# A change to a kernel

A Trainium2 kernel in raw Bass. Each change is traced through the code before it is run; then its result is given, and at the end why.

## The inputs

The reference program's inputs, by name, type and shape:

~~~text
dense_ctx: float32 [512, 16]
ids: int32 [512, 32]
tbl_0: float32 [1250, 32]
tbl_1: float32 [12500, 32]
tbl_2: float32 [1250, 32]
tbl_3: float32 [1000, 32]
tbl_4: float32 [125000, 32]
tbl_5: float32 [1000, 32]
tbl_6: float32 [12500, 32]
tbl_7: float32 [1250, 32]
tbl_8: float32 [12500, 32]
tbl_9: float32 [12500, 32]
tbl_10: float32 [1000, 32]
tbl_11: float32 [1250, 32]
tbl_12: float32 [125000, 32]
tbl_13: float32 [12500, 32]
tbl_14: float32 [125000, 32]
tbl_15: float32 [1000, 32]
tbl_16: float32 [125000, 32]
tbl_17: float32 [1250, 32]
tbl_18: float32 [12500, 32]
tbl_19: float32 [125000, 32]
tbl_20: float32 [125000, 32]
tbl_21: float32 [12500, 32]
tbl_22: float32 [1000, 32]
tbl_23: float32 [1250, 32]
tbl_24: float32 [125000, 32]
tbl_25: float32 [1250, 32]
tbl_26: float32 [1250, 32]
tbl_27: float32 [1250, 32]
tbl_28: float32 [1250, 32]
tbl_29: float32 [1000, 32]
tbl_30: float32 [1000, 32]
tbl_31: float32 [1000, 32]
W_top1: float32 [272, 512]
b_top1: float32 [512]
W_top2: float32 [512, 256]
b_top2: float32 [256]
W_top3: float32 [256, 1]
L0_rec_filter_0: float32 [1, 1024, 128]
L0_rec_filter_1: float32 [1, 4096, 128]
~~~

## The kernel

This version passes the check below.

~~~python
from contextlib import ExitStack
import concourse.bass as bass
from concourse import mybir
ALU = mybir.AluOpType
ACT = mybir.ActivationFunctionType
F32 = mybir.dt.float32
F32R = mybir.dt.float32r
I32 = mybir.dt.int32
P = 128
def cin_tower(nc, dense_ctx, ids, tables, W_top1, b_top1, W_top2, b_top2, W_top3,
              filter_0, filter_1, eye, fold_scale, out):
    B, D_CTX = dense_ctx.shape
    F = ids.shape[1]
    D = tables[0].shape[1]
    N = filter_0.shape[2]
    H1 = W_top1.shape[1]
    H2 = W_top2.shape[1]
    BT = B // P
    DC = 4
    C = DC * P
    CPB = D // DC
    CHUNKS = BT * CPB
    ROWS = F + 16
    KT = 4
    TILES = DC * CHUNKS
    HB = C // N
    DQ = (4, 3, 4, 3)
    DQ_LAST = (3, 3, 3, 3)
    A_CHUNK, D_CHUNK = DC * F // HB - sum(DQ), sum(DQ)
    A_MOST = F // HB - min(DQ)
    LAG = 3
    RD, RA = 3, 2
    PR = 4
    EARLY = 3 * F // 4
    EARLY_NEXT = 22
    GATHER_CHUNKS = 20
    assert (F, D, N, B % P, DC) == (32, 32, 128, 0, 4)
    xt = nc.dram_tensor("xt_scratch", (CHUNKS, ROWS, C), F32).ap()
    w0_mm = nc.dram_tensor("w0_second_index_twice", (F, 2 * F, N), F32).ap()
    w0_hh = nc.dram_tensor("w0_first_index_twice", (2 * F, F, N), F32).ap()
    CH = ROWS * C
    with ExitStack() as ctx:
        def sb(name, shape, dt=F32):
            return ctx.enter_context(nc.sbuf_tensor(name, shape, dt))
        def psum(name, shape):
            return ctx.enter_context(nc.psum_tensor(name, shape, F32))
        def sem(name):
            return ctx.enter_context(nc.semaphore(name))
        acc0 = psum("acc0", [P, C])
        prod = psum("prod", [P, C])
        xm_ps = psum("xm_ps", [P, C])
        yd = psum("yd", [P, RD, C])
        ya = psum("ya", [P, RA, C])
        identity = sb("identity", [P, P])
        halves = sb("halves", [P, 1])
        idx = sb("idx", [P, BT, F], I32)
        emb = sb("emb", [P, BT, F * D])
        emb_sorted = sb("emb_sorted", [P, CPB, F * DC])
        xt_stage = sb("xt_stage", [P, CPB, P])
        xb = sb("xb", [P, KT, C])
        xm = sb("xm", [P, C])
        x16 = sb("x16", [3 * F, 2, C])
        hi = sb("hi", [P, 2, C], F32R)
        lo = sb("lo", [P, 2, C], F32R)
        small = sb("small", [3 * F, C])
        small_split = sb("small_split", [3 * F, C], F32R)
        prev_hi = sb("prev_hi", [P, 3, C], F32R)
        prev_lo = sb("prev_lo", [P, 3, C], F32R)
        w1_hi = sb("w1_hi", [P, F, N], F32R)
        w1_lo = sb("w1_lo", [P, F, N], F32R)
        scaled = sb("scaled", [P, PR, A_MOST * C])
        scaled_flat = scaled[:].rearrange("p r c -> p (r c)")
        w1_raw = scaled_flat[:, 0:F * N].rearrange("p (h n) -> p h n", h=F)
        w0_a, w0_b = (scaled_flat[:, F * N + KT * N * r:F * N + KT * N * (r + 1)].rearrange("p (t n) -> p t n", t=KT)
                      for r in range(2))
        w16 = scaled_flat[0:3 * F, (F + 2 * KT) * N:(F + 2 * KT + 1) * N]
        quarter = sb("quarter", [P, 2, C])
        part = sb("part", [P, PR, 2, N])
        acc = sb("acc", [P, 2, 2, N])
        w0_hi = sb("w0_hi", [P, KT, N], F32R)
        w0_lo = sb("w0_lo", [P, KT, N], F32R)
        w16_split = sb("w16_split", [3 * F, N], F32R)
        sum0 = sb("sum0", [P, 2, C])
        half_sum = sb("half_sum", [P, 2 * P])
        pooled0 = sb("pooled0", [P, BT, P])
        pooled1_b = sb("pooled1_b", [P, BT, P])
        pooled1 = sb("pooled1", [P, BT, P])
        ctx_in = sb("ctx_in", [P, BT, D_CTX])
        ctx_t = sb("ctx_t", [D_CTX, B])
        ctx_share = sb("ctx_share", [P, H1 // P, B])
        wt1_sb = sb("wt1_sb", [P, 2, H1])
        wt1_ctx = sb("wt1_ctx", [D_CTX, H1])
        wt2_sb = sb("wt2_sb", [P, H1 // P, H2])
        wt3_sb = sb("wt3_sb", [P, H2 // P])
        bt1_sb = sb("bt1_sb", [P, H1 // P])
        bt2_sb = sb("bt2_sb", [P, H2 // P])
        tower_ps = [prod[:], xm_ps[:], ya[:, 0, :], ya[:, 1, :]]
        h1 = scaled[:, 0, 0:4 * C].rearrange("p (q c) -> p q c", q=4)
        h1_sum = scaled[:, 1, 0:4 * C].rearrange("p (q c) -> p q c", q=4)
        h2 = xb[:, 0:H2 // P, :]
        y = small[0:1, :]
        ids_loaded = sem("ids_loaded")
        later_ids_loaded = sem("later_ids_loaded")
        consts_loaded = sem("consts_loaded")
        w0_doubled = sem("w0_doubled")
        w0_loaded = sem("w0_loaded")
        w1_loaded = sem("w1_loaded")
        tower_loaded = sem("tower_loaded")
        w0_folded = sem("w0_folded")
        w_hi_ready = sem("w_hi_ready")
        w_lo_ready = sem("w_lo_ready")
        gathered_first = sem("gathered_first")
        gathered = [sem(f"gathered_{t}") for t in range(BT)]
        sorted_d = sem("sorted_d")
        xt_first_written = sem("xt_first_written")
        xt_written = sem("xt_written")
        xm_loaded = sem("xm_loaded")
        xb_loaded = [sem(f"xb_loaded_{r}") for r in range(2)]
        x16_loaded = sem("x16_loaded")
        xm_in_psum = sem("xm_in_psum")
        product_ready = sem("product_ready")
        hi_ready = sem("hi_ready")
        lo_ready = sem("lo_ready")
        split_used = sem("split_used")
        small_ready = sem("small_ready")
        small_hi_ready = sem("small_hi_ready")
        small_lo_ready = sem("small_lo_ready")
        l0_done = sem("l0_done")
        prev_hi_ready = sem("prev_hi_ready")
        prev_lo_ready = sem("prev_lo_ready")
        summed0 = sem("summed0")
        a_ready = sem("a_ready")
        a_used = sem("a_used")
        d_ready = sem("d_ready")
        halved = [sem(f"halved_{r}") for r in range(PR)]
        quartered = sem("quartered")
        last_added = sem("last_added")
        part_ready = sem("part_ready")
        chained = sem("chained")
        summed1 = sem("summed1")
        folded0 = sem("folded0")
        pooled1_turned = sem("pooled1_turned")
        pooled1_ready = sem("pooled1_ready")
        ctx_turned = sem("ctx_turned")
        ctx_ready = sem("ctx_ready")
        ctx_mm = sem("ctx_mm")
        ctx_share_ready = sem("ctx_share_ready")
        tower_sum = sem("tower_sum")
        tower_mm = sem("tower_mm")
        tower_relu = sem("tower_relu")
        y_ready = sem("y_ready")
        y_written = sem("y_written")
        TURN_LEAD = 3
        TURNS = ((1, 2), (2, 2))
        SORT_PARTS = 4
        def turning(c):
            return c + TURN_LEAD in [bt * CPB for bt in range(1, BT)]
        def turns_before(c):
            return 2 * (1 + sum(1 for bt in range(1, BT) if bt * CPB - TURN_LEAD < c))
        def dq(tile):
            return DQ_LAST[tile % DC] if tile >= TILES - DC else DQ[tile % DC]
        def aq(tile):
            return F // HB - dq(tile)
        def a_number(c, q, j):
            n = turns_before(c) + A_CHUNK * c + sum(aq(DC * c + t) for t in range(q)) + j
            if turning(c):
                n += sum(1 for at in TURNS if at <= (q, j))
            return n
        def turn_number(bt, half_of):
            return half_of if bt == 0 else a_number(bt * CPB - TURN_LEAD, *TURNS[half_of]) - 1
        D_BANKS = [(tile, j) for tile in range(TILES) for j in range(dq(tile))]
        def d_number(tile, j):
            return sum(dq(t) for t in range(tile)) + j
        def chain_base(tile):
            return HB * d_number(tile, 0) + tile + 2 * (tile == TILES)
        def quarters(tile):
            return tile + sum(aq(t) - 4 for t in range(tile))
        def scale_of(tile, h):
            c, q = tile // DC, tile % DC
            at = h * D + DC * (c % CPB) + q
            return emb[:, c // CPB, at:at + 1]
        def dram(tensor, offset, dims):
            return bass.AP(tensor.tensor, offset, dims)
        block = ctx.enter_context(nc.Block())
        @block.sync
        def _(sp):
            sp.dma_start(idx[:, 0, :], ids[0:P, :]).then_inc(ids_loaded, 16)
            sp.dma_start(identity[:], eye).then_inc(consts_loaded, 16)
            sp.dma_start(halves[:], fold_scale).then_inc(consts_loaded, 16)
            sp.dma_start(ctx_in[:], dense_ctx.rearrange("(t p) f -> p t f", p=P)).then_inc(consts_loaded, 16)
            sp.dma_start(idx[:, 1:BT, :], ids[P:B, :].rearrange("(t p) f -> p t f", p=P)).then_inc(later_ids_loaded, 16)
            for h in range(0, F, HB):
                sp.dma_start(w1_raw[:, h:h + HB, :], dram(filter_1, h * N * N, [[N, P], [N * N, HB], [1, N]])).then_inc(
                    w1_loaded, 16)
            def write_xt(bt, start, stop, done=xt_written):
                at = (bt * CPB + start) * CH
                piece = xt_stage[:, start:stop, :]
                sp.dma_start(dram(xt, at, [[P, P], [CH, stop - start], [1, P]]), piece).then_inc(done, 16)
                sp.dma_start(dram(xt, at + F * C, [[P, 64], [CH, stop - start], [1, P]]), piece[0:64]).then_inc(done, 16)
            def load_xm(c):
                if c > 0:
                    sp.wait_ge(xm_in_psum, c)
                sp.dma_start(xm[:], dram(xt, c * CH, [[C, F], [0, 4], [1, C]])).then_inc(xm_loaded, 16)
            def load_xb(c, r):
                if c > 0:
                    sp.wait_ge(product_ready, KT * (c - 1) + 2 * r + 2)
                sp.dma_start(xb[:, 2 * r:2 * r + 2, :], dram(xt, c * CH + 2 * C * r, [[C, F], [KT * C, 4], [1, 2 * C]])
                             ).then_inc(xb_loaded[r], 16)
            def load_x16(c):
                if c > 0:
                    sp.wait_ge(small_ready, c)
                for s in range(2):
                    sp.dma_start(x16[:, s, :], dram(xt, c * CH + 16 * C * s, [[0, 3], [C, F], [1, C]])).then_inc(
                        x16_loaded, 16)
            def load_l0(c):
                load_xm(c)
                load_xb(c, 0)
                load_x16(c)
                load_xb(c, 1)
            sp.wait_ge(a_used, 1)
            write_xt(0, 0, 2, xt_first_written)
            sp.wait_ge(xt_first_written, 32)
            load_l0(0)
            load_l0(1)
            sp.wait_ge(a_used, 2)
            write_xt(0, 2, 4)
            write_xt(0, 4, CPB)
            sp.wait_ge(xt_written, 64)
            for c in range(2, CHUNKS):
                bt = c // CPB
                if c % CPB == 0:
                    sp.wait_ge(a_used, turn_number(bt, 1) + 1)
                    write_xt(bt, 0, 4)
                    write_xt(bt, 4, CPB)
                    sp.wait_ge(xt_written, 64 * (bt + 1))
                load_l0(c)
            sp.wait_ge(y_ready, 1)
            sp.dma_start(out.rearrange("b o -> o b"), y).then_inc(y_written, 16)
            sp.wait_ge(y_written, 16)
        @block.gpsimd
        def _(pool):
            def gather(bt, f, done):
                pool.indirect_dma_start(
                    emb[:, bt, D * f:D * (f + 1)], None, tables[f],
                    bass.IndirectOffsetOnAxis(ap=idx[:, bt, f:f + 1], axis=0)).then_inc(done, 16)
            pool.wait_ge(ids_loaded, 16)
            for f in range(EARLY):
                gather(0, f, gathered_first)
            for f in range(EARLY, F):
                gather(0, f, gathered[0])
            pool.wait_ge(later_ids_loaded, 16)
            for f in range(EARLY_NEXT):
                gather(1, f, gathered[1])
            def halve(tile):
                pool.wait_ge(a_used, a_number(tile // DC, tile % DC, 3) + 1)
                piece = scaled[:, tile % PR, :]
                pool.dma_start(piece[:, 0:2 * C], piece[:, 2 * C:4 * C], accum_op=ALU.add).then_inc(halved[tile % PR], 16)
            def sum_up(tile):
                piece, four = scaled[:, tile % PR, :], quarter[:, tile % 2, :]
                if tile > 1:
                    pool.wait_ge(part_ready, tile - 1)
                pool.wait_ge(halved[tile % PR], 16 * (tile // PR + 1))
                pool.tensor_tensor(four, piece[:, 0:C], piece[:, C:2 * C], ALU.add).then_inc(quartered, 1)
                pool.wait_ge(quartered, quarters(tile) + 1)
                if aq(tile) == 5:
                    pool.wait_ge(a_used, a_number(tile // DC, tile % DC, 4) + 1)
                    pool.tensor_tensor(four, four, piece[:, 4 * C:5 * C], ALU.add).then_inc(quartered, 1)
                    pool.wait_ge(quartered, quarters(tile) + 2)
                if tile >= PR:
                    pool.wait_ge(chained, chain_base(tile - PR) + 2)
                pool.tensor_tensor(part[:, tile % PR].rearrange("p i n -> p (i n)"), four[:, 0:2 * N], four[:, 2 * N:4 * N],
                                   ALU.add).then_inc(part_ready, 1)
            def sum_last():
                tile = TILES - 1
                piece, four = scaled[:, tile % PR, :], quarter[:, tile % 2, :]
                pool.wait_ge(part_ready, tile - 1)
                for j in range(1, aq(tile)):
                    pool.wait_ge(a_used, a_number(tile // DC, tile % DC, j) + 1)
                    before = piece[:, 0:C] if j == 1 else four
                    if j > 1:
                        pool.wait_ge(last_added, j - 1)
                    pool.tensor_tensor(four, before, piece[:, C * j:C * (j + 1)], ALU.add).then_inc(last_added, 1)
                    if j == 2:
                        sum_up(tile - 1)
                pool.wait_ge(last_added, aq(tile) - 1)
                pool.tensor_tensor(part[:, tile % PR].rearrange("p i n -> p (i n)"), four[:, 0:2 * N], four[:, 2 * N:4 * N],
                                   ALU.add).then_inc(part_ready, 1)
            def fold0(bt):
                pool.wait_ge(summed0, CPB * (bt + 1))
                pool.tensor_tensor(half_sum[:], sum0[:, bt % 2, 0:2 * P], sum0[:, bt % 2, 2 * P:C], ALU.add).then_inc(folded0, 1)
                pool.wait_ge(folded0, 2 * bt + 1)
                pool.tensor_tensor(pooled0[:, bt, :], half_sum[:, 0:P], half_sum[:, P:2 * P], ALU.add).then_inc(folded0, 1)
            def small_product(c):
                pool.wait_ge(x16_loaded, 32 * (c + 1))
                pool.wait_ge(small_lo_ready, c)
                pool.tensor_tensor(small[:], x16[:, 0, :], x16[:, 1, :], ALU.mult).then_inc(small_ready, 1)
            def small_low(c):
                pool.wait_ge(small_hi_ready, c + 1)
                low_third = small_split[0:F]
                pool.tensor_tensor(low_third, small[0:F], low_third.bitcast(F32), ALU.subtract).then_inc(small_lo_ready, 1)
            later = [(bt, f) for bt in range(1, BT) for f in range(F)][EARLY_NEXT:]
            per_tile = [len(later) * k // (DC * GATHER_CHUNKS) for k in range(DC * GATHER_CHUNKS + 1)]
            small_product(1)
            for c in range(CHUNKS):
                if c + 1 < CHUNKS:
                    small_low(c + 1)
                for q in range(DC):
                    if DC * c + q == TILES - 1:
                        sum_last()
                        continue
                    halve(DC * c + q)
                    if c + q > 0:
                        sum_up(DC * c + q - 1)
                    if c < GATHER_CHUNKS:
                        for bt, f in later[per_tile[DC * c + q]:per_tile[DC * c + q + 1]]:
                            gather(bt, f, gathered[bt])
                    if q == 1 and GATHER_CHUNKS <= c < CHUNKS - 2:
                        small_product(c + 2)
                    if q == 1 and c % CPB == CPB - 1:
                        fold0(c // CPB)
        @block.scalar
        def _(act):
            for r in range(2):
                act.dma_start(dram(w0_mm, r * F * N, [[2 * F * N, F], [1, F * N]]),
                              dram(filter_0, 0, [[F * N, F], [1, F * N]])).then_inc(w0_doubled, 16)
                act.dma_start(dram(w0_hh, r * F * F * N, [[F * N, F], [1, F * N]]),
                              dram(filter_0, 0, [[F * N, F], [1, F * N]])).then_inc(w0_doubled, 16)
            act.wait_ge(w0_doubled, 64)
            act.dma_start(w0_a, dram(w0_mm, 0, [[(2 * F + 1) * N, F], [KT * N, 4], [1, KT * N]])).then_inc(
                w0_loaded, 16)
            for t in range(KT):
                act.dma_start(w0_b[:, t, :], dram(w0_hh, t * F * N, [[(F + 1) * N, F], [KT * F * N, 4], [1, N]])
                              ).then_inc(w0_loaded, 16)
            for r in range(3):
                act.dma_start(w16[F * r:F * (r + 1)], dram(w0_mm, 16 * N, [[(2 * F + 1) * N, F], [1, N]])).then_inc(
                    w0_loaded, 16)
            act.dma_start(wt1_sb[:], W_top1[0:2 * P, :].rearrange("(t p) n -> p t n", p=P)).then_inc(tower_loaded, 16)
            act.dma_start(wt1_ctx[:], W_top1[2 * N:2 * N + D_CTX, :]).then_inc(tower_loaded, 16)
            act.dma_start(wt2_sb[:], W_top2.rearrange("(t p) n -> p t n", p=P)).then_inc(tower_loaded, 16)
            with nc.allow_non_contiguous_dma(reason="a few hundred words, once"):
                act.dma_start(wt3_sb[:], W_top3.rearrange("(t p) n -> p (t n)", p=P)).then_inc(tower_loaded, 16)
                act.dma_start(bt1_sb[:], b_top1.rearrange("(t p) -> p t", p=P)).then_inc(tower_loaded, 16)
                act.dma_start(bt2_sb[:], b_top2.rearrange("(t p) -> p t", p=P)).then_inc(tower_loaded, 16)
            act.wait_ge(w0_loaded, 16 * (KT + 4))
            act.activation(w16_split[:], w16, ACT.Copy).then_inc(w_hi_ready, 1)
            act.wait_ge(w0_folded, 2)
            act.activation(w0_hi[:], w0_a, ACT.Copy).then_inc(w_hi_ready, 1)
            act.wait_ge(ctx_turned, 1)
            act.activation(ctx_t[:], acc0[0:D_CTX, :], ACT.Copy).then_inc(ctx_ready, 1)
            act.wait_ge(w1_loaded, 16 * (F // HB))
            for s in range(2):
                act.activation(w1_hi[:, s * F // 2:(s + 1) * F // 2, :], w1_raw[:, s * F // 2:(s + 1) * F // 2, :],
                               ACT.Copy).then_inc(w_hi_ready, 1)
            def copy_ctx_share(q):
                act.wait_ge(ctx_mm, q + 1)
                act.activation(ctx_share[:, q, :], yd[:, q % 2, :], ACT.Identity,
                               bias=bt1_sb[:, q:q + 1]).then_inc(ctx_share_ready, 1)
            act.wait_ge(tower_loaded, 16 * 6)
            for q in range(H1 // P):
                copy_ctx_share(q)
            def sort_d(bt, fields):
                act.activation(emb_sorted[:, :, DC * fields.start:DC * fields.stop].rearrange("b g (h d) -> b g h d", d=DC),
                               emb[:, bt, D * fields.start:D * fields.stop].rearrange("b (h g d) -> b g h d", g=CPB, d=DC),
                               ACT.Copy).then_inc(sorted_d, 1)
            def stage_xt(bt, half_of):
                n = turn_number(bt, half_of)
                act.wait_ge(a_ready, n + 1)
                if bt > 0 and half_of == 0:
                    act.wait_ge(xt_written, 64 * bt)
                act.activation(xt_stage[:, 4 * half_of:4 * half_of + 4, :], ya[:, n % RA, :], ACT.Copy).then_inc(a_used, 1)
            def copy_xm(c):
                act.wait_ge(xm_loaded, 16 * (c + 1))
                if c > 0:
                    act.wait_ge(product_ready, KT * c)
                act.activation(xm_ps[:], xm[:], ACT.Copy).then_inc(xm_in_psum, 1)
            def split_high(c, k):
                n = KT * c + k
                act.wait_ge(product_ready, n + 1)
                if n > 1:
                    act.wait_ge(split_used, n - 1)
                act.activation(hi[:, n % 2, :], prod[:], ACT.Copy).then_inc(hi_ready, 1)
            def small_high(c):
                act.wait_ge(small_ready, c + 1)
                if c > 0:
                    act.wait_ge(l0_done, c)
                act.activation(small_split[:], small[:], ACT.Copy).then_inc(small_hi_ready, 1)
            def prev_high(c):
                act.wait_ge(l0_done, c + 1)
                if c > 2:
                    act.wait_ge(d_ready, D_CHUNK * (c - 2))
                act.activation(prev_hi[:, c % 3, :], acc0[:], ACT.Relu).then_inc(prev_hi_ready, 1)
            def scale_bank(c, q, j):
                n, tile = a_number(c, q, j), DC * c + q
                act.wait_ge(a_ready, n + 1)
                if j == 0 and tile >= PR:
                    act.wait_ge(part_ready, tile - PR + 1)
                for i in range(HB):
                    op = act.activation(scaled[:, tile % PR, C * j + N * i:C * j + N * (i + 1)],
                                        ya[:, n % RA, N * i:N * (i + 1)], ACT.Copy,
                                        scale=scale_of(tile, HB * (dq(tile) + j) + i))
                op.then_inc(a_used, 1)
            act.wait_ge(gathered_first, 16 * EARLY)
            sort_d(0, slice(0, EARLY))
            act.wait_ge(gathered[0], 16 * (F - EARLY))
            sort_d(0, slice(EARLY, F))
            stage_xt(0, 0)
            stage_xt(0, 1)
            copy_xm(0)
            split_high(0, 0)
            small_high(0)
            for k in range(1, KT):
                split_high(0, k)
            prev_high(0)
            for c in range(CHUNKS):
                for q in range(DC):
                    for j in range(aq(DC * c + q)):
                        if turning(c) and (q, j) in TURNS:
                            stage_xt((c + TURN_LEAD) // CPB, TURNS.index((q, j)))
                        scale_bank(c, q, j)
                        if turning(c) and q == 0 and j < SORT_PARTS:
                            bt = (c + TURN_LEAD) // CPB
                            if j == 0:
                                act.wait_ge(gathered[bt], 16 * F)
                            sort_d(bt, slice(F * j // SORT_PARTS, F * (j + 1) // SORT_PARTS))
                        if (c, q) == (0, 0):
                            if j == 0:
                                copy_xm(1)
                            if j == 1:
                                split_high(1, 0)
                            if j == 2:
                                split_high(1, 1)
                            if j == 3:
                                small_high(1)
                        elif j == 0 and (q < 3 and c + 1 < CHUNKS):
                            split_high(c + 1, q + 1)
                        if j == 0 and (q == 3 and c + 2 < CHUNKS):
                            split_high(c + 2, 0)
                        if (q, j) == (3, 1) and c + 1 < CHUNKS:
                            prev_high(c + 1)
                        if c + 2 < CHUNKS:
                            if (q, j) == (2, 2):
                                copy_xm(c + 2)
                            if (q, j) == (3, 3):
                                small_high(c + 2)
            for s, bts in enumerate((slice(0, BT - 1), slice(BT - 1, BT))):
                act.wait_ge(pooled1_turned, s + 1)
                act.activation(pooled1[:, bts], acc0[:, P * bts.start:P * bts.stop].rearrange("p (t b) -> p t b", b=P),
                               ACT.Copy).then_inc(pooled1_ready, 1)
            for q in range(H1 // P):
                act.wait_ge(tower_sum, q + 1)
                act.activation(h1[:, q, :], h1_sum[:, q, :], ACT.Relu).then_inc(tower_relu, 1)
            act.wait_ge(tower_mm, H1 // P + H2 // P)
            for q in range(H2 // P):
                act.activation(h2[:, q, :], yd[:, q, :], ACT.Relu,
                               bias=bt2_sb[:, q:q + 1]).then_inc(tower_relu, 1)
            act.wait_ge(tower_mm, H1 // P + H2 // P + 1)
            act.activation(y, acc0[0:1, :], ACT.Copy).then_inc(y_ready, 1)
        @block.vector
        def _(dve):
            dve.wait_ge(consts_loaded, 48)
            dve.wait_ge(w0_loaded, 16 * (4 + KT))
            dve.tensor_tensor(w0_a, w0_a, w0_b, ALU.add).then_inc(w0_folded, 1)
            dve.wait_ge(w0_folded, 1)
            dve.tensor_scalar(w0_a[:, 0, :], w0_a[:, 0, :], halves[:, 0:1], None, ALU.mult).then_inc(w0_folded, 1)
            dve.wait_ge(w_hi_ready, 2)
            dve.tensor_tensor(w0_lo[:], w0_a, w0_hi[:].bitcast(F32), ALU.subtract).then_inc(w_lo_ready, 1)
            low_third = w16_split[2 * F:3 * F]
            dve.tensor_tensor(low_third, w16[2 * F:3 * F], low_third.bitcast(F32), ALU.subtract).then_inc(w_lo_ready, 1)
            for s in range(2):
                dve.wait_ge(w_hi_ready, 3 + s)
                fields = slice(s * F // 2, (s + 1) * F // 2)
                dve.tensor_tensor(w1_lo[:, fields, :], w1_raw[:, fields, :], w1_hi[:, fields, :].bitcast(F32),
                                  ALU.subtract).then_inc(w_lo_ready, 1)
            def product(c, k):
                n = KT * c + k
                if k == 0:
                    dve.wait_ge(xm_in_psum, c + 1)
                if k % 2 == 0:
                    dve.wait_ge(xb_loaded[k // 2], 16 * (c + 1))
                if n > 0:
                    dve.wait_ge(lo_ready, n)
                dve.tensor_tensor(prod[:], xb[:, k, :], xm_ps[:], ALU.mult).then_inc(product_ready, 1)
            def split_low(c, k):
                n = KT * c + k
                dve.wait_ge(hi_ready, n + 1)
                dve.tensor_tensor(lo[:, n % 2, :], prod[:], hi[:, n % 2, :].bitcast(F32), ALU.subtract).then_inc(lo_ready, 1)
            def prev_low(c):
                dve.wait_ge(prev_hi_ready, c + 1)
                dve.scalar_tensor_tensor(prev_lo[:, c % 3, :], acc0[:], 0.0, prev_hi[:, c % 3, :].bitcast(F32),
                                         ALU.max, ALU.subtract).then_inc(prev_lo_ready, 1)
            def add_to_sum0(c):
                bt = c // CPB
                total = sum0[:, bt % 2, :]
                if c % CPB == 0:
                    if bt > 1:
                        dve.wait_ge(folded0, 2 * bt - 2)
                    dve.tensor_scalar(total, acc0[:], 0.0, None, ALU.max).then_inc(summed0, 1)
                else:
                    dve.wait_ge(summed0, c)
                    dve.scalar_tensor_tensor(total, acc0[:], 0.0, total, ALU.max, ALU.add).then_inc(summed0, 1)
            def first_small():
                dve.wait_ge(x16_loaded, 32)
                dve.tensor_tensor(small[:], x16[:, 0, :], x16[:, 1, :], ALU.mult).then_inc(small_ready, 1)
                dve.wait_ge(small_hi_ready, 1)
                low_third = small_split[0:F]
                dve.tensor_tensor(low_third, small[0:F], low_third.bitcast(F32), ALU.subtract).then_inc(small_lo_ready, 1)
            def small_product(c):
                dve.wait_ge(x16_loaded, 32 * (c + 1))
                dve.wait_ge(small_lo_ready, c)
                dve.tensor_tensor(small[:], x16[:, 0, :], x16[:, 1, :], ALU.mult).then_inc(small_ready, 1)
            def add_bank(tile, j):
                n, base, last = d_number(tile, j), chain_base(tile), dq(tile) - 1
                dve.wait_ge(d_ready, n + 1)
                if j == 0:
                    if tile < TILES - 1:
                        dve.wait_ge(part_ready, tile + 1)
                    if tile > 1:
                        dve.wait_ge(chained, chain_base(tile - 1))
                for i in range(HB):
                    y_part, chain = yd[:, n % RD, N * i:N * (i + 1)], acc[:, tile % 2, i % 2, :]
                    before = part[:, tile % PR, i, :] if (j == 0 and i < 2) else chain
                    after = y_part if (j, i) == (last, HB - 1) else chain
                    if j > 0 or i > 1:
                        dve.wait_ge(chained, base + HB * j + i - 1)
                    if tile == TILES - 1 and j == 0 and i < 2:
                        dve.tensor_scalar(after, y_part, scale_of(tile, i), None, ALU.mult).then_inc(chained, 1)
                    else:
                        dve.scalar_tensor_tensor(after, y_part, scale_of(tile, HB * j + i), before,
                                                 ALU.mult, ALU.add).then_inc(chained, 1)
            def end_of_chains(tile):
                last = dq(tile) - 1
                return yd[:, d_number(tile, last) % RD, N * (HB - 1):N * HB]
            def join_chains(tile):
                total = end_of_chains(tile)
                base = chain_base(tile) + HB * dq(tile)
                dve.wait_ge(chained, base)
                dve.tensor_tensor(total, total, acc[:, tile % 2, 0, :], ALU.add).then_inc(chained, 1)
                if tile == TILES - 1:
                    dve.wait_ge(part_ready, TILES)
                    for i in range(2):
                        dve.wait_ge(chained, base + 1 + i)
                        dve.tensor_tensor(total, total, part[:, tile % PR, i, :], ALU.add).then_inc(chained, 1)
            def add_to_sum1(tile):
                bt = tile // (DC * CPB)
                dve.wait_ge(chained, chain_base(tile + 1))
                if tile % (DC * CPB) == 0:
                    dve.tensor_scalar(pooled1_b[:, bt, :], end_of_chains(tile), 0.0, None, ALU.max).then_inc(summed1, 1)
                else:
                    dve.wait_ge(summed1, tile)
                    dve.scalar_tensor_tensor(pooled1_b[:, bt, :], end_of_chains(tile), 0.0, pooled1_b[:, bt, :],
                                             ALU.max, ALU.add).then_inc(summed1, 1)
            product(0, 0)
            first_small()
            for k in range(KT):
                split_low(0, k)
                if k + 1 < KT:
                    product(0, k + 1)
            prev_low(0)
            add_to_sum0(0)
            product(1, 0)
            split_low(1, 0)
            product(1, 1)
            for c in range(CHUNKS + 1):
                for q in range(DC):
                    tile = DC * c + q - LAG
                    if tile >= TILES:
                        break
                    for j in range(dq(tile)):
                        if tile >= 0:
                            add_bank(tile, j)
                            if j == dq(tile) - 1:
                                join_chains(tile)
                        if j == 0 and (q < 3 and c + 1 < CHUNKS):
                            split_low(c + 1, q + 1)
                        if j == 0 and (q == 3 and c + 2 < CHUNKS):
                            split_low(c + 2, 0)
                        if j == 2 and (q < 2 and c + 1 < CHUNKS):
                            product(c + 1, q + 2)
                        if j == 2 and (q >= 2 and c + 2 < CHUNKS):
                            product(c + 2, q - 2)
                        if (q, j) == (2, 1) and c < GATHER_CHUNKS:
                            small_product(c + 2)
                        if (q, j) == (3, 1) and c + 1 < CHUNKS:
                            prev_low(c + 1)
                            add_to_sum0(c + 1)
                        if tile >= 0 and j == dq(tile) - 1:
                            add_to_sum1(tile)
            dve.wait_ge(ctx_share_ready, H1 // P)
            for q in range(H1 // P):
                dve.wait_ge(tower_mm, q + 1)
                dve.tensor_tensor(h1_sum[:, q, :], tower_ps[q], ctx_share[:, q, :], ALU.add).then_inc(tower_sum, 1)
        @block.tensor
        def _(pe):
            pe.wait_ge(consts_loaded, 48)
            for t in range(BT):
                turn = pe.transpose(acc0[0:D_CTX, P * t:P * (t + 1)], ctx_in[:, t, :], identity[:])
            turn.then_inc(ctx_turned, 1)
            pe.wait_ge(ctx_ready, 1)
            pe.wait_ge(tower_loaded, 16 * 6)
            for q in range(H1 // P):
                if q > 1:
                    pe.wait_ge(ctx_share_ready, q - 1)
                pe.matmul(yd[:, q % 2, :], wt1_ctx[:, P * q:P * (q + 1)], ctx_t[:], start=True,
                          stop=True).then_inc(ctx_mm, 1)
            def three_passes(dst, v_hi, v_lo, m_hi, m_lo, start, stop):
                pe.matmul(dst, v_hi, m_hi, start=start, stop=False)
                pe.matmul(dst, v_hi, m_lo, start=False, stop=False)
                return pe.matmul(dst, v_lo, m_hi, start=False, stop=stop)
            def turn_x(bt, half_of):
                n = turn_number(bt, half_of)
                if n >= RA:
                    pe.wait_ge(a_used, n - RA + 1)
                for q in range(4):
                    turn = pe.transpose(ya[:, n % RA, P * q:P * (q + 1)], emb_sorted[:, 4 * half_of + q, :], identity[:])
                turn.then_inc(a_ready, 1)
            def layer0(c, k):
                n = KT * c + k
                if k == 0 and c > 0:
                    pe.wait_ge(prev_hi_ready, c)
                    pe.wait_ge(summed0, c)
                pe.wait_ge(lo_ready, n + 1)
                three_passes(acc0[:], w0_hi[:, k, :], w0_lo[:, k, :], hi[:, n % 2, :], lo[:, n % 2, :],
                             k == 0, False).then_inc(split_used, 1)
            def layer0_rest(c):
                pe.wait_ge(small_lo_ready, c + 1)
                pe.matmul(acc0[:], w16_split[:], small_split[:], start=False, stop=True).then_inc(l0_done, 1)
            def bank(dst, c, q, fields):
                cols = slice(P * q, P * (q + 1))
                return three_passes(dst, prev_hi[:, c % 3, cols], prev_lo[:, c % 3, cols], w1_hi[:, fields, :],
                                    w1_lo[:, fields, :], True, True)
            def tower_pooled0(q):
                pe.matmul(tower_ps[q], wt1_sb[:, 0, P * q:P * (q + 1)], pooled0[:], start=True, stop=False)
            def bank_a(c, q, j):
                n, first = a_number(c, q, j), HB * (dq(DC * c + q) + j)
                pe.wait_ge(a_used, n - RA + 1)
                bank(ya[:, n % RA, :], c, q, slice(first, first + HB)).then_inc(a_ready, 1)
            def bank_d(tile, j):
                n = d_number(tile, j)
                if n >= RD:
                    before, k = D_BANKS[n - RD]
                    if k == dq(before) - 1:
                        pe.wait_ge(summed1, before + 1)
                    else:
                        pe.wait_ge(chained, chain_base(before) + HB * (k + 1))
                bank(yd[:, n % RD, :], tile // DC, tile % DC, slice(HB * j, HB * (j + 1))).then_inc(d_ready, 1)
            pe.wait_ge(sorted_d, 2)
            turn_x(0, 0)
            turn_x(0, 1)
            pe.wait_ge(w_lo_ready, 2)
            for k in range(KT):
                layer0(0, k)
            layer0_rest(0)
            pe.wait_ge(w_lo_ready, 4)
            pe.wait_ge(ctx_share_ready, H1 // P)
            for c in range(CHUNKS + 1):
                if c < CHUNKS:
                    pe.wait_ge(prev_hi_ready, c + 1)
                    pe.wait_ge(prev_lo_ready, c + 1)
                for q in range(DC):
                    tile = DC * c + q - LAG
                    if tile >= TILES:
                        break
                    for j in range(max(aq(DC * c + q), dq(tile))):
                        if turning(c) and (q, j) in TURNS:
                            bt = (c + TURN_LEAD) // CPB
                            pe.wait_ge(sorted_d, 2 + SORT_PARTS * bt)
                            turn_x(bt, TURNS.index((q, j)))
                        if c < CHUNKS and j < aq(DC * c + q):
                            bank_a(c, q, j)
                        if tile >= 0 and j < dq(tile):
                            bank_d(tile, j)
                    if (c, q) == (0, 0):
                        layer0(1, 0)
                    if q < 3 and c + 1 < CHUNKS:
                        layer0(c + 1, q + 1)
                        if q == 2:
                            layer0_rest(c + 1)
                    if q == 3 and c + 2 < CHUNKS:
                        layer0(c + 2, 0)
                    if DC * c + q == TILES - 1:
                        pe.wait_ge(folded0, 2 * BT)
                        tower_pooled0(0)
                        tower_pooled0(1)
                    if DC * c + q == TILES:
                        pe.wait_ge(a_used, a_number(CHUNKS - 1, DC - 1, aq(TILES - 1) - 1) + 1)
                        tower_pooled0(2)
                        pe.wait_ge(summed1, DC * CPB * (BT - 1))
                        for t in range(BT - 1):
                            turn = pe.transpose(acc0[:, P * t:P * (t + 1)], pooled1_b[:, t, :], identity[:])
                        turn.then_inc(pooled1_turned, 1)
                    if DC * c + q == TILES + 1:
                        tower_pooled0(3)
            def tower_pooled1(bts):
                for q in range(H1 // P):
                    mm = pe.matmul(tower_ps[q][:, P * bts.start:P * bts.stop], wt1_sb[:, 1, P * q:P * (q + 1)], pooled1[:, bts],
                                   start=False, stop=bts.stop == BT)
                    if bts.stop == BT:
                        mm.then_inc(tower_mm, 1)
            pe.wait_ge(pooled1_ready, 1)
            tower_pooled1(slice(0, BT - 1))
            pe.wait_ge(summed1, TILES)
            pe.transpose(acc0[:, P * (BT - 1):], pooled1_b[:, BT - 1, :], identity[:]).then_inc(pooled1_turned, 1)
            pe.wait_ge(pooled1_ready, 2)
            tower_pooled1(slice(BT - 1, BT))
            for t in range(H1 // P):
                pe.wait_ge(tower_relu, t + 1)
                for q in range(H2 // P):
                    mm = pe.matmul(yd[:, q, :], wt2_sb[:, t, P * q:P * (q + 1)], h1[:, t, :],
                                   start=t == 0, stop=t == H1 // P - 1)
                    if t == H1 // P - 1:
                        mm.then_inc(tower_mm, 1)
            for t in range(H2 // P):
                pe.wait_ge(tower_relu, H1 // P + t + 1)
                mm = pe.matmul(acc0[0:1, :], wt3_sb[:, t:t + 1], h2[:, t, :], start=t == 0, stop=t == H2 // P - 1)
            mm.then_inc(tower_mm, 1)
def kernel(**inputs):
    import numpy as np
    import concourse.bacc as bacc
    from concourse.bass_utils import run_bass_kernel_spmd
    nc = bacc.Bacc("TRN2", target_bir_lowering=False, num_devices=1)
    arrays = {}
    def given(name, a):
        arrays[f"in_{name}"] = np.ascontiguousarray(a)
        a = arrays[f"in_{name}"]
        return nc.dram_tensor(f"in_{name}", a.shape, mybir.dt.from_np(a.dtype), kind="ExternalInput").ap()
    n_fields = inputs["ids"].shape[1]
    scale = np.ones((P, 1), np.float32)
    scale[::4] = 0.5
    args = [given("dense_ctx", inputs["dense_ctx"]), given("ids", inputs["ids"]),
            [given(f"tbl_{f}", inputs[f"tbl_{f}"]) for f in range(n_fields)]]
    args += [given(n, inputs[n]) for n in ("W_top1", "b_top1", "W_top2", "b_top2", "W_top3",
                                           "L0_rec_filter_0", "L0_rec_filter_1")]
    args += [given("eye", np.eye(P, dtype=np.float32)), given("fold_scale", scale)]
    y = nc.dram_tensor("y", (inputs["ids"].shape[0], 1), F32, kind="ExternalOutput").ap()
    cin_tower(nc, *args, y)
    r = run_bass_kernel_spmd(nc, [arrays], core_ids=[0])
    return r.results[0]["y"]
~~~

## The check

Each version is built for the chip and then run in the instruction-level simulator with its race detector on. The run must end, and the outputs must be finite and agree with the reference within bounds. A version can fail by a data race, a semaphore race, a deadlock, NaN or inf, wrong values, a read of memory that it has not written, or a refusal by the build. The simulator fills memory that was never written with NaN and refuses most reads of bytes that still belong to an earlier tile. The race detector takes semaphore waits and drains, with what follows from them, as order. Queue order serves between TensorE's matmuls and transposes, except in the row-tile case below; on another engine it does not order a compute instruction's write after an earlier compute instruction's read, whatever the distance. It also counts as data races, when nothing orders them, two engines on one PSUM bank and 32-partition quadrant, reads included; two matmuls from different row tiles of one tiling mode into one bank and quadrant; and two Pool instructions in which different Q7 cores both read or both write the same 16 partitions, the cores being counted from each operand's start partition. A wait on an engine's compute instruction covers its earlier compute instructions. Most reads of SBUF or PSUM bytes last written under another tensor's name are refused, padding included.

## Change 1, to the kernel above

~~~diff
--- before.py
+++ after.py
@@ -87,7 +87,6 @@
         pooled1 = sb("pooled1", [P, BT, P])
         ctx_in = sb("ctx_in", [P, BT, D_CTX])
         ctx_t = sb("ctx_t", [D_CTX, B])
-        ctx_share = sb("ctx_share", [P, H1 // P, B])
         wt1_sb = sb("wt1_sb", [P, 2, H1])
         wt1_ctx = sb("wt1_ctx", [D_CTX, H1])
         wt2_sb = sb("wt2_sb", [P, H1 // P, H2])
@@ -96,9 +95,9 @@
         bt2_sb = sb("bt2_sb", [P, H2 // P])
         tower_ps = [prod[:], xm_ps[:], ya[:, 0, :], ya[:, 1, :]]
         h1 = scaled[:, 0, 0:4 * C].rearrange("p (q c) -> p q c", q=4)
-        h1_sum = scaled[:, 1, 0:4 * C].rearrange("p (q c) -> p q c", q=4)
         h2 = xb[:, 0:H2 // P, :]
         y = small[0:1, :]
+        EARLY_B, LAST_B = slice(0, B - P), slice(B - P, B)
         ids_loaded = sem("ids_loaded")
         later_ids_loaded = sem("later_ids_loaded")
         consts_loaded = sem("consts_loaded")
@@ -143,11 +142,11 @@
         pooled1_ready = sem("pooled1_ready")
         ctx_turned = sem("ctx_turned")
         ctx_ready = sem("ctx_ready")
-        ctx_mm = sem("ctx_mm")
-        ctx_share_ready = sem("ctx_share_ready")
-        tower_sum = sem("tower_sum")
-        tower_mm = sem("tower_mm")
-        tower_relu = sem("tower_relu")
+        l1_mm = sem("l1_mm")
+        l2_mm = sem("l2_mm")
+        l3_mm = sem("l3_mm")
+        h1_ready = sem("h1_ready")
+        h2_ready = sem("h2_ready")
         y_ready = sem("y_ready")
         y_written = sem("y_written")
         TURN_LEAD = 3
@@ -171,6 +170,7 @@
         D_BANKS = [(tile, j) for tile in range(TILES) for j in range(dq(tile))]
         def d_number(tile, j):
             return sum(dq(t) for t in range(tile)) + j
+        last_banks = [yd[:, d_number(TILES - 1, j) % RD, :] for j in range(RD)]
         def chain_base(tile):
             return HB * d_number(tile, 0) + tile + 2 * (tile == TILES)
         def quarters(tile):
@@ -234,7 +234,7 @@
                     write_xt(bt, 4, CPB)
                     sp.wait_ge(xt_written, 64 * (bt + 1))
                 load_l0(c)
-            sp.wait_ge(y_ready, 1)
+            sp.wait_ge(y_ready, 2)
             sp.dma_start(out.rearrange("b o -> o b"), y).then_inc(y_written, 16)
             sp.wait_ge(y_written, 16)
         @block.gpsimd
@@ -351,13 +351,7 @@
             for s in range(2):
                 act.activation(w1_hi[:, s * F // 2:(s + 1) * F // 2, :], w1_raw[:, s * F // 2:(s + 1) * F // 2, :],
                                ACT.Copy).then_inc(w_hi_ready, 1)
-            def copy_ctx_share(q):
-                act.wait_ge(ctx_mm, q + 1)
-                act.activation(ctx_share[:, q, :], yd[:, q % 2, :], ACT.Identity,
-                               bias=bt1_sb[:, q:q + 1]).then_inc(ctx_share_ready, 1)
             act.wait_ge(tower_loaded, 16 * 6)
-            for q in range(H1 // P):
-                copy_ctx_share(q)
             def sort_d(bt, fields):
                 act.activation(emb_sorted[:, :, DC * fields.start:DC * fields.stop].rearrange("b g (h d) -> b g h d", d=DC),
                                emb[:, bt, D * fields.start:D * fields.stop].rearrange("b (h g d) -> b g h d", g=CPB, d=DC),
@@ -442,19 +436,33 @@
                                 copy_xm(c + 2)
                             if (q, j) == (3, 3):
                                 small_high(c + 2)
-            for s, bts in enumerate((slice(0, BT - 1), slice(BT - 1, BT))):
-                act.wait_ge(pooled1_turned, s + 1)
-                act.activation(pooled1[:, bts], acc0[:, P * bts.start:P * bts.stop].rearrange("p (t b) -> p t b", b=P),
-                               ACT.Copy).then_inc(pooled1_ready, 1)
-            for q in range(H1 // P):
-                act.wait_ge(tower_sum, q + 1)
-                act.activation(h1[:, q, :], h1_sum[:, q, :], ACT.Relu).then_inc(tower_relu, 1)
-            act.wait_ge(tower_mm, H1 // P + H2 // P)
-            for q in range(H2 // P):
-                act.activation(h2[:, q, :], yd[:, q, :], ACT.Relu,
-                               bias=bt2_sb[:, q:q + 1]).then_inc(tower_relu, 1)
-            act.wait_ge(tower_mm, H1 // P + H2 // P + 1)
-            act.activation(y, acc0[0:1, :], ACT.Copy).then_inc(y_ready, 1)
+            def copy_pooled1(n, bts):
+                act.wait_ge(pooled1_turned, n + 1)
+                turned = acc0[:, 0:B - P] if n == 0 else last_banks[1][:, 0:P]
+                act.activation(pooled1[:, bts], turned.rearrange("p (t b) -> p t b", b=P), ACT.Copy).then_inc(pooled1_ready, 1)
+            def relu_h1(n, rows):
+                for q in range(H1 // P):
+                    act.wait_ge(l1_mm, n * H1 // P + q + 1)
+                    act.activation(h1[:, q, rows], tower_ps[q][:, rows], ACT.Relu,
+                                   bias=bt1_sb[:, q:q + 1]).then_inc(h1_ready, 1)
+            def relu_h2(m, n, rows, bank):
+                act.wait_ge(l2_mm, n * H2 // P + m + 1)
+                act.activation(h2[:, m, rows], bank[:, 0:rows.stop - rows.start], ACT.Relu,
+                               bias=bt2_sb[:, m:m + 1]).then_inc(h2_ready, 1)
+            def copy_y(n, rows, bank):
+                act.wait_ge(l3_mm, n + 1)
+                act.activation(y[:, rows], bank[0:1, 0:rows.stop - rows.start], ACT.Copy).then_inc(y_ready, 1)
+            copy_pooled1(0, slice(0, BT - 1))
+            act.wait_ge(part_ready, TILES - DC + 1)
+            relu_h1(0, EARLY_B)
+            relu_h2(0, 0, EARLY_B, acc0[:])
+            copy_pooled1(1, slice(BT - 1, BT))
+            relu_h1(1, LAST_B)
+            relu_h2(1, 0, EARLY_B, last_banks[0])
+            relu_h2(0, 1, LAST_B, last_banks[2])
+            relu_h2(1, 1, LAST_B, acc0[:])
+            copy_y(0, EARLY_B, last_banks[0])
+            copy_y(1, LAST_B, prod[:])
         @block.vector
         def _(dve):
             dve.wait_ge(consts_loaded, 48)
@@ -585,10 +593,6 @@
                             add_to_sum0(c + 1)
                         if tile >= 0 and j == dq(tile) - 1:
                             add_to_sum1(tile)
-            dve.wait_ge(ctx_share_ready, H1 // P)
-            for q in range(H1 // P):
-                dve.wait_ge(tower_mm, q + 1)
-                dve.tensor_tensor(h1_sum[:, q, :], tower_ps[q], ctx_share[:, q, :], ALU.add).then_inc(tower_sum, 1)
         @block.tensor
         def _(pe):
             pe.wait_ge(consts_loaded, 48)
@@ -596,12 +600,6 @@
                 turn = pe.transpose(acc0[0:D_CTX, P * t:P * (t + 1)], ctx_in[:, t, :], identity[:])
             turn.then_inc(ctx_turned, 1)
             pe.wait_ge(ctx_ready, 1)
-            pe.wait_ge(tower_loaded, 16 * 6)
-            for q in range(H1 // P):
-                if q > 1:
-                    pe.wait_ge(ctx_share_ready, q - 1)
-                pe.matmul(yd[:, q % 2, :], wt1_ctx[:, P * q:P * (q + 1)], ctx_t[:], start=True,
-                          stop=True).then_inc(ctx_mm, 1)
             def three_passes(dst, v_hi, v_lo, m_hi, m_lo, start, stop):
                 pe.matmul(dst, v_hi, m_hi, start=start, stop=False)
                 pe.matmul(dst, v_hi, m_lo, start=False, stop=False)
@@ -628,8 +626,14 @@
                 cols = slice(P * q, P * (q + 1))
                 return three_passes(dst, prev_hi[:, c % 3, cols], prev_lo[:, c % 3, cols], w1_hi[:, fields, :],
                                     w1_lo[:, fields, :], True, True)
-            def tower_pooled0(q):
-                pe.matmul(tower_ps[q], wt1_sb[:, 0, P * q:P * (q + 1)], pooled0[:], start=True, stop=False)
+            def tower_ctx(q, rows):
+                pe.matmul(tower_ps[q][:, rows], wt1_ctx[:, P * q:P * (q + 1)], ctx_t[:, rows], start=True, stop=False)
+            def tower_pooled0(q, rows):
+                pe.matmul(tower_ps[q][:, rows], wt1_sb[:, 0, P * q:P * (q + 1)],
+                          pooled0[:, rows.start // P:rows.stop // P], start=False, stop=False)
+            def tower_pooled1(q, rows, bts):
+                pe.matmul(tower_ps[q][:, rows], wt1_sb[:, 1, P * q:P * (q + 1)], pooled1[:, bts],
+                          start=False, stop=True).then_inc(l1_mm, 1)
             def bank_a(c, q, j):
                 n, first = a_number(c, q, j), HB * (dq(DC * c + q) + j)
                 pe.wait_ge(a_used, n - RA + 1)
@@ -651,7 +655,7 @@
                 layer0(0, k)
             layer0_rest(0)
             pe.wait_ge(w_lo_ready, 4)
-            pe.wait_ge(ctx_share_ready, H1 // P)
+            pe.wait_ge(tower_loaded, 16 * 6)
             for c in range(CHUNKS + 1):
                 if c < CHUNKS:
                     pe.wait_ge(prev_hi_ready, c + 1)
@@ -677,42 +681,53 @@
                             layer0_rest(c + 1)
                     if q == 3 and c + 2 < CHUNKS:
                         layer0(c + 2, 0)
+                    if DC * c + q == TILES - 2:
+                        tower_ctx(0, EARLY_B)
+                        tower_ctx(1, EARLY_B)
                     if DC * c + q == TILES - 1:
                         pe.wait_ge(folded0, 2 * BT)
-                        tower_pooled0(0)
-                        tower_pooled0(1)
+                        tower_pooled0(0, EARLY_B)
+                        tower_pooled0(1, EARLY_B)
                     if DC * c + q == TILES:
                         pe.wait_ge(a_used, a_number(CHUNKS - 1, DC - 1, aq(TILES - 1) - 1) + 1)
-                        tower_pooled0(2)
                         pe.wait_ge(summed1, DC * CPB * (BT - 1))
                         for t in range(BT - 1):
                             turn = pe.transpose(acc0[:, P * t:P * (t + 1)], pooled1_b[:, t, :], identity[:])
                         turn.then_inc(pooled1_turned, 1)
+                        tower_ctx(2, EARLY_B)
+                        tower_pooled0(2, EARLY_B)
                     if DC * c + q == TILES + 1:
-                        tower_pooled0(3)
-            def tower_pooled1(bts):
-                for q in range(H1 // P):
-                    mm = pe.matmul(tower_ps[q][:, P * bts.start:P * bts.stop], wt1_sb[:, 1, P * q:P * (q + 1)], pooled1[:, bts],
-                                   start=False, stop=bts.stop == BT)
-                    if bts.stop == BT:
-                        mm.then_inc(tower_mm, 1)
-            pe.wait_ge(pooled1_ready, 1)
-            tower_pooled1(slice(0, BT - 1))
+                        tower_ctx(3, EARLY_B)
+                        tower_pooled0(3, EARLY_B)
+                        pe.wait_ge(pooled1_ready, 1)
+                        for q1 in range(H1 // P):
+                            tower_pooled1(q1, EARLY_B, slice(0, BT - 1))
+            def layer2(m, n, rows, bank):
+                for t in range(H1 // P):
+                    pe.wait_ge(h1_ready, n * H1 // P + t + 1)
+                    mm = pe.matmul(bank[:, 0:rows.stop - rows.start], wt2_sb[:, t, P * m:P * (m + 1)], h1[:, t, rows],
+                                   start=t == 0, stop=t == H1 // P - 1)
+                mm.then_inc(l2_mm, 1)
+            def layer3(n, rows, bank):
+                for m in range(H2 // P):
+                    pe.wait_ge(h2_ready, n * H2 // P + m + 1)
+                    mm = pe.matmul(bank[0:1, 0:rows.stop - rows.start], wt3_sb[:, m:m + 1], h2[:, m, rows],
+                                   start=m == 0, stop=m == H2 // P - 1)
+                mm.then_inc(l3_mm, 1)
+            layer2(0, 0, EARLY_B, acc0[:])
+            for q in range(H1 // P):
+                tower_ctx(q, LAST_B)
+                tower_pooled0(q, LAST_B)
             pe.wait_ge(summed1, TILES)
-            pe.transpose(acc0[:, P * (BT - 1):], pooled1_b[:, BT - 1, :], identity[:]).then_inc(pooled1_turned, 1)
+            pe.transpose(last_banks[1][:, 0:P], pooled1_b[:, BT - 1, :], identity[:]).then_inc(pooled1_turned, 1)
             pe.wait_ge(pooled1_ready, 2)
-            tower_pooled1(slice(BT - 1, BT))
-            for t in range(H1 // P):
-                pe.wait_ge(tower_relu, t + 1)
-                for q in range(H2 // P):
-                    mm = pe.matmul(yd[:, q, :], wt2_sb[:, t, P * q:P * (q + 1)], h1[:, t, :],
-                                   start=t == 0, stop=t == H1 // P - 1)
-                    if t == H1 // P - 1:
-                        mm.then_inc(tower_mm, 1)
-            for t in range(H2 // P):
-                pe.wait_ge(tower_relu, H1 // P + t + 1)
-                mm = pe.matmul(acc0[0:1, :], wt3_sb[:, t:t + 1], h2[:, t, :], start=t == 0, stop=t == H2 // P - 1)
-            mm.then_inc(tower_mm, 1)
+            for q in range(H1 // P):
+                tower_pooled1(q, LAST_B, slice(BT - 1, BT))
+            layer2(1, 0, EARLY_B, last_banks[0])
+            layer2(0, 1, LAST_B, last_banks[2])
+            layer2(1, 1, LAST_B, acc0[:])
+            layer3(0, EARLY_B, last_banks[0])
+            layer3(1, LAST_B, prod[:])
 def kernel(**inputs):
     import numpy as np
     import concourse.bacc as bacc
~~~

### Trace

1. Hunks in order.
 - `ctx_share` and `h1_sum` go. `EARLY_B` and `LAST_B` split the batch columns.
 - `ctx_mm`, `ctx_share_ready`, `tower_sum`, `tower_mm` and `tower_relu` go. `l1_mm`, `l2_mm`, `l3_mm`, `h1_ready` and `h2_ready` come.
 - `last_banks` names the three `yd` banks in last-tile order.
 - SP waits for `y_ready` 2.
 - ACT loses `copy_ctx_share`. Its tail becomes `copy_pooled1`, `relu_h1`, `relu_h2`, `copy_y`, with a wait on `part_ready`.
 - DVE loses its tower additions.
 - PE loses the early context matmuls and the `ctx_share_ready` waits, and waits for `tower_loaded` before its main loop. It gains `tower_ctx`, split `tower_pooled0` and `tower_pooled1`, `layer2` and `layer3`, which use `prod`, `xm_ps`, `ya`, `acc0` and `yd`.

2. Constants. The bank-wide context output gives B = 512, so BT = 4, CPB = 8, CHUNKS = 32 and TILES = 128. `EARLY_B` is 0:384 and `LAST_B` is 384:512. H1//P is 4 (`tower_ps` has four entries, `h1` four rows). The calls with m = 0 and 1 imply H2//P = 2. `d_number(127, 0)` = 31*14 + 9 = 443, and 443 % 3 = 2. So `last_banks[0]` is yd slot 2, `[1]` is slot 0 and `[2]` is slot 1.

3. Removed waits. Did `ctx_share_ready` protect anything else? Its yd reads went with it. The overwriting of `w1_raw` by `scale_bank` needs DVE's `w1_lo` reads done. `scale_bank` waits `a_ready`, and PE issues `bank_a` only after `pe.wait_ge(w_lo_ready, 4)`. The write of acc0 by `layer0(0, 0)` needs ACT's copy into `ctx_t`, which `pe.wait_ge(ctx_ready, 1)` covers. Both close.

4. `tower_ctx(0, EARLY_B)` at c = 31, q = 2 writes `prod`, and `tower_ctx(1, ...)` writes `xm_ps`. Can product 127 or its splits still be reading them? PE ran `layer0(31, 3)` at c = 30, q = 2, with `lo_ready` >= 128. `split_low` there waited for `hi_ready` 128, and it follows the last product on DVE. Closed. `ctx_t` and `wt1_ctx` were awaited earlier.

5. `tower_ctx(2)` and `(3)` write the ya banks after `a_used` has reached its total, so ACT has read every A bank. Each group opens with `start=True` on the context matmul, and pooled0 and pooled1 follow with `start=False` on the same columns. The later `tower_ctx(q, LAST_B)` clears the bank's bits again. Is an EARLY group still open, or being read by ACT? `layer2(0, 0, ...)` before it waits for `h1_ready` 1 to 4, so all four EARLY reads are done. Closed, bank sharing included.

6. h1 lies in scaled slot 0, last used by tile 124. ACT waits `part_ready` >= 128 - 4 + 1 = 125, which is the last addition of `sum_up(124)`. That covers Pool's reads, and the halving DMA through `halved[0]`. The same wait covers `small_low(31)`, which read `small` and sits earlier on Pool after `small_hi_ready` 32, so y over `small` is ordered too. h2 lies over xb rows 0 and 1. ACT waited for `product_ready` 128 in `split_high(31, 3)`. All closed.

7. Deadlock? At TILES + 1 PE waits for `pooled1_ready` 1 before it issues tile 127's D banks. ACT's copy needs only `pooled1_turned` 1, which PE raised at TILES. ACT's next wait, `part_ready` 125, needs Pool at `sum_up(124)`, which needs `chained` for tile 120 and ACT banks already made. None of it needs tile 127. No cycle. The inner variable is `q1`, so `q` stays intact.

8. acc0. The transposes into columns 0:384 follow `folded0` 8, hence `summed0` 32 and, earlier on DVE, `prev_low(31)`. PE also holds `prev_hi_ready` 32. ACT's `copy_pooled1(0)` reads acc0 and raises `pooled1_ready` 1, which PE has before `layer2(0, 0, EARLY_B, acc0[:])`. `relu_h2(0, 0)` reads acc0. The next writer is `layer2(1, 1, LAST_B, acc0[:])`, after `pooled1_ready` 2, an increment ACT makes after `relu_h2(0, 0)`. Closed.

9. yd. The transpose into `last_banks[1]` follows `summed1` 128, DVE's last instruction, so all three banks are free of DVE. `copy_pooled1(1)` reads slot 0 with `pooled1_turned` 2. `layer2(1, 0, EARLY_B, last_banks[0])` raises `l2_mm` 2, and `layer2(0, 1, LAST_B, last_banks[2])` raises 3. The ACT waits are 0*2+1+1 = 2, 2+0+1 = 3 and 2+1+1 = 4, matching PE's order.

10. `layer3(0, EARLY_B, last_banks[0])` writes yd slot 2, partition 0, columns 0:384. The reader of this bank is `relu_h2(1, 0, EARLY_B, last_banks[0])`, which reads columns 0:384 on all partitions and raises `h2_ready` from 1 to 2. Does PE wait for 2 before its first write there? The loop starts at m = 0 with `pe.wait_ge(h2_ready, n * H2 // P + m + 1)` = 1. That value was raised by `relu_h2(0, 0)`, the acc0 reader. The m = 0 matmul is issued next, with `start=True`, into `last_banks[0]`. The wait for 2 stands only before the m = 1 matmul.

11. Could an earlier PE wait supply the order? After `layer2(1, 0)` PE's waits are `h1_ready` 5 to 8 in the two LAST layer-2 calls, then `h2_ready` 1. ACT raises `h1_ready` 8 at the end of `relu_h1(1, LAST_B)`, which comes before `relu_h2(1, 0)` in its program. `pooled1_ready` 2 is earlier still. No PE wait before the m = 0 matmul covers the read. In the other direction, `relu_h2(1, 0)` waits only for `l2_mm` 2. Nothing orders the pair: one engine writes bytes another is reading, in one bank and quadrant. The Trainium skill's PSUM page says that a TensorE write against a ScalarE read there raises `PSUM_COLLISION`, without arbitration.

12. The rest. `layer3(1, LAST_B, prod[:])` overwrites prod, whose reader `relu_h1(1)` at q = 0 is covered by `h1_ready` 8. `copy_y(0)` and `copy_y(1)` write disjoint columns and SP waits for both. Each new semaphore has one incrementing engine.

13. Weighing. The tower sums, reuse of slot 0, and other bank handovers close. The unclosed pair is the first layer-3 matmul against `relu_h2(1, 0)` on yd slot 2. It is absent from the wait graph on every schedule, so a detector of unordered accesses should name it before values matter. Wrong values are only a possible later effect. The forecast is a data race.

Verdict before the run: it fails with a data race (chance of passing: 3 in 100).

### Result

The version failed with a data race.

~~~text
PsumBankConflict: PSUM bank conflict (core 0): Activation READ(yd) and the earlier PE WRITE(yd) both use PSUM bank 5, partitions 0-31, and nothing orders them: the earlier instruction is PE instruction #3569 and engine Activation is only synchronized with PE instructions through #3560.
Prior Instruction I-16260 :  PE Matmult wait:S[h2_ready]>=1 out=[dt.float32@yd_set+1024:[[1536, 1], [1, 384]]] in=[dt.float32@xb_set:[[2048, 128], [1, 384]], dt.float32@wt3_sb_set:[[2, 128], [1, 1]]] start_tensor_calc=True stop_tensor_calc=False tile_size=(128, 32) tile_position=(0, 0) 
Current Instruction I-5870 : ACT Activation wait:S[l2_mm]>=2 out=[dt.float32@xb_set+512:[[2048, 128], [1, 384]]] in=[dt.float32@yd_set+1024:[[1536, 128], [1, 384]], dt.float32@bt2_sb_set+1:[[2, 128], [1, 1]], 1, 0] func=ActivationFunctionType.Relu  update:S[h2_ready]++1
~~~

## Trying a fix

Step 10 found this: PE Matmult I-16260, waiting `h2_ready` >= 1, writes yd+1024 (slot 2, bank 5) against Activation I-5870's read. ACT is synchronized with PE only through #3560, short of #3569. `last_banks[1]` serves instead: `pooled1_ready` 2 covers its last reader, and the early m = 0 start stays.

~~~diff
--- before.py
+++ after.py
@@ -462,5 +462,5 @@
             relu_h2(0, 1, LAST_B, last_banks[2])
             relu_h2(1, 1, LAST_B, acc0[:])
-            copy_y(0, EARLY_B, last_banks[0])
+            copy_y(0, EARLY_B, last_banks[1])
             copy_y(1, LAST_B, prod[:])
         @block.vector
@@ -727,5 +727,5 @@
             layer2(0, 1, LAST_B, last_banks[2])
             layer2(1, 1, LAST_B, acc0[:])
-            layer3(0, EARLY_B, last_banks[0])
+            layer3(0, EARLY_B, last_banks[1])
             layer3(1, LAST_B, prod[:])
 def kernel(**inputs):
~~~

PE already holds `summed1` 128 and `pooled1_ready` 2, so neither DVE nor `copy_pooled1(1)` still uses yd slot 0 when layer 3 writes it. `copy_y(0)` reads the same bank after `l3_mm` 1, and no later write touches it. `layer3(1)` into `prod` is covered by `h1_ready` 8. Waits and counts are unchanged, so no cycle is added; the remaining risk is a second fault in the rearranged tower that this one hid. Chance of passing: 91 in 100.

The patched version passed the check.

The pass confirms that moving layer 3's EARLY output to `last_banks[1]` cures the unordered pair: the bank still being read is no longer written. No order is added and nothing of the change is given up; the m = 0 matmul may still overlap `relu_h2(1, 0)`. The two edited lines belong together and were tested together. The patched version was not run on a chip.

## Why change 1 failed

The rule that decides the case, in the check and the Trainium skill's PSUM page alike, is that two engines must not use one bank and 32-partition quadrant unordered. Before the change, layer 3 wrote `acc0`, whose last reader PE had covered with `pooled1_ready` 2; nothing rewrote the `yd` banks that ACT read for h2.

The result on a chip could be wrong: on overlap the skill gives `PSUM_COLLISION` and mostly wrong data for the reader; without overlap, a matmul landing first would feed ReLU overwritten sums on partition 0. Neither was run.

The trace in hindsight. The forecast was right. Steps 10 and 11 decided it and hold: the wait of 1 belongs to the `acc0` reader, and the PE waits up to that point are all met before the end of `relu_h2(1, 0)`. Step 2's slot arithmetic, which places the bank, holds too. The failing run's message names this conflict alone; the patched version's pass agrees with steps 5 to 9 and 12 on the remaining handovers.

To carry over. When a PSUM bank is reused, check that before the first new write into it some wait, the nearest one or an earlier one, covers the other engines' earlier accesses to that very bank and quadrant, not only the instruction that produced the first operand.
